# A change to a kernel

A Trainium2 kernel in raw Bass. Each change is traced through the code before it is run; then its result is given, and at the end why.

## The inputs

From the reference program:

~~~python
kernel_name = 'mk_lm_tower_d1_tok_ids512_r4_37d9fa'
~~~

The reference program's inputs, by name, type and shape:

~~~text
x: int32 [8, 1024]
L0_tok_emb_2: float32 [25000, 128]
L0_tok_emb_3: float32 [25000, 128]
L0_tok_emb_4: float32 [25000, 128]
L0_tok_proj_w: float32 [128, 384]
L0_tok_proj_b: float32 [128]
L0_attn_dw: float32 [128, 128, 3]
L0_attn_db: float32 [128]
L0_attn_wq_cr: float32 [128, 128]
L0_attn_bq_cr: float32 [128]
L0_attn_wk_cr: float32 [128, 128]
L0_attn_bk_cr: float32 [128]
L0_attn_wv_cr: float32 [128, 128]
L0_attn_bv_cr: float32 [128]
L0_attn_ln_cr_g: float32 [128]
L0_attn_ln_cr_b: float32 [128]
L0_attn_wq_d: float32 [128, 128]
L0_attn_bq_d: float32 [128]
L0_attn_wk_d: float32 [128, 128]
L0_attn_bk_d: float32 [128]
L0_attn_wv_d: float32 [128, 128]
L0_attn_bv_d: float32 [128]
L0_attn_ln_d_g: float32 [128]
L0_attn_ln_d_b: float32 [128]
L0_attn_wq_c: float32 [128, 128]
L0_attn_bq_c: float32 [128]
L0_attn_wk_c: float32 [128, 128]
L0_attn_bk_c: float32 [128]
L0_attn_wv_c: float32 [128, 128]
L0_attn_bv_c: float32 [128]
L0_attn_ln_c_g: float32 [128]
L0_attn_ln_c_b: float32 [128]
L0_attn_temp: float32 []
L0_attn_gw: float32 [3, 384]
L0_attn_gb: float32 [3]
L0_ffn_W_router: float32 [128, 32]
L0_ffn_b_router: float32 [32]
L0_ffn_W_up: float32 [8, 128, 341]
L0_ffn_b_up: float32 [8, 341]
L0_ffn_W_down: float32 [32, 341, 128]
L0_ffn_b_down: float32 [32, 128]
~~~

## The kernel

This version passes the check below. Parts that the changes do not touch are left out, as marked.

~~~python
from contextlib import ExitStack
import concourse.bass as bass
from concourse import mybir
ALU = mybir.AluOpType
ACT = mybir.ActivationFunctionType
AX_X = mybir.AxisListType.X
F32 = mybir.dt.float32
F32R = mybir.dt.float32r
BF16 = mybir.dt.bfloat16
I32 = mybir.dt.int32
F16 = mybir.dt.float16
B, S, C = 8, 1024, 128
P = 128
NT = S // P
TOK = B * S
TT = TOK // P
# ... lines 17 to 19 left out
NE, GROUP = 32, 4
# ... lines 21 to 24 left out
TOPK = TOK // NE
HALVES = TOPK // P
# ... lines 27 to 34 left out
EH = NE // SHARES
CHUNKS = P // EH
SPLIT = 576
# ... lines 38 to 41 left out
for _name, _width in (("conv", 3 * C), ("k_d", C), ("qk_c", 2 * C), ("v_d", VW), ("v_c", VW), ("k_cr", C), ("v_cr", VW)):
    WCOL[_name] = (_at, _at + _width)
    _at += _width
WSPLIT = _at
for _name, _width in (("v_nat", 3 * C), ("q_cr", C), ("q_d", C), ("proj", 3 * C), ("router", NE)):
    WCOL[_name] = (_at, _at + _width)
    _at += _width
WALL = _at
COL = dict(db=0, bq_cr=1, bk_cr=2, bq_d=3, bk_d=4, ln_g=5, ln_b=8, bv=11, gw=14)
NCOL = 23
ROW, _at = {}, 0
for _name, _width in (("proj_b", C), ("bqk_c", 2 * C), ("bv", 3 * C), ("ln_g", 3 * C), ("ln_b", 3 * C),
                      ("b_router", NE), ("gb", 3), ("temp", 1)):
    ROW[_name] = (_at, _at + _width)
    _at += _width
NROW = _at
CON, _at = {}, 0
for _name, _width in (("ident", P), ("same", P), ("upto", P), ("after", P), ("pair", P), ("pair_below", P),
                      ("below", P), ("slot", TOPK),
                      ("slotcol", HALVES), ("slotmid", HALVES)):
    CON[_name] = (_at, _at + _width)
    _at += _width
NCON = _at
NEAR = 2 * P
WHO = dict(gram="av", xT="av", qk_raw="v", down="av", k_d="av", k_cr="av", q_c="av", k_c="av",
           v_cr="v", v_dc="v", x2T="a", route="v", probT="a")
AHEAD_OF_LOOP = """gram0 gram1 gram2 gram3 gram4 gram5 xT0 k_d0 gram6 gram7 v_dc0 gram8 qk_raw0 qk_raw1 v_dc1 v_dc2 v_dc3
    xT1 qk_raw2 qk_raw3 k_d1 down0 k_cr0 v_cr0 v_cr1"""
FIRST = ("v_dc4 v_dc5 | v_dc6 v_dc7", "k_c0 k_c1 | q_c0", "gram0+ | ", "| gram1+", "| gram2+", "q_c1 | gram3+",
         "| gram4+", "gram5+ |", "gram6+ |", "| gram7+", "xT0+ | gram8+", "k_d0+ | qk_raw0+", "qk_raw1+ | v_dc0+",
         "| gram0++", "xT1+ |", "k_d1+ | qk_raw2+", "down0+ | qk_raw3+", "k_cr0+ | gram1++", "| v_cr0+",
         "v_cr1+ | v_dc1+", "k_c0+ | gram2++", "k_c1+ | v_dc2+ v_dc3+", "x2T0 q_c0+ | v_dc4+ gram3++",
         "route0 | v_dc5+ gram4++")
SECOND = ("v_dc6 | v_dc7", "| gram5+", "| q_c1", "xT0+ |", "gram6+ | v_dc0+", "k_d0+ | v_dc1+",
          "gram7+ | v_dc2+", "qk_raw0+ | v_dc3+", "| gram8+", "x2T1- | qk_raw1+", "| route1-", "| gram0++", "xT1+ |",
          "k_d1+ | qk_raw2+", "down0+ | qk_raw3+", "k_cr0+ | gram1++", "| v_cr0+", "| gram2++",
          "k_c0+ | v_cr1+", "k_c1+ | v_dc4+", "q_c0+ | gram3++", "gram4++ | v_dc5+", "x2T0 | v_dc6+", "gram5++ v_dc7+ | route0")
STEADY = ("| xT0+", "q_c1 | ", "k_d0+ | v_dc0+", "gram6+ | v_dc1+", "qk_raw0+ | v_dc2+", "gram7+ | v_dc3+",
          "qk_raw1+ |", "gram8+ |", "|", "x2T1- |", "xT1+ | route1-", "k_d1+ | qk_raw2+", "down0+ | qk_raw3+",
# ... lines 81 to 87 stand in the diff
N = B * UNITS
TAIL = 14
ITEMS = [named(word, 0) for word in AHEAD_OF_LOOP.split()]
PRE = len(ITEMS)
BANK = [k % 4 for k in range(PRE)]
PLACED = {}
for _b in range(B + 1):
    for _i, _line in enumerate(DRAIN if _b == B else LAST if _b == B - 1 else FIRST if _b == 0 else SECOND if _b == 1 else STEADY):
        for _where, _part in enumerate(_line.split("|")):
            _kept = [n for n in (named(word, _b) for word in _part.split()) if 0 <= n[1] < B]
            PLACED[_b * UNITS + _i, _where] = range(len(ITEMS), len(ITEMS) + len(_kept))
            ITEMS += _kept
AT = {item: k for k, item in enumerate(ITEMS)}
SLOT_OF = {ITEMS[k]: s for (s, _), ks in PLACED.items() for k in ks}
A_COUNT, V_COUNT = [0], [0]
for _name, _s, _j in ITEMS:
    A_COUNT.append(A_COUNT[-1] + ("a" in WHO[_name] and (_name, _j) != ("gram", NT)))
    V_COUNT.append(V_COUNT[-1] + ("v" in WHO[_name] and (_name, _j) != ("gram", 0)))
def a_done(*item):
    return A_COUNT[AT[item] + 1]
def v_done(*item):
    return V_COUNT[AT[item] + 1]
def routed(s, j):
    return range(*((0, 4), (4, 7 if s == B - 1 else 8), (7, 8))[j])
def items_at(s):
    return (*PLACED.get((s, 0), ()), *PLACED.get((s, 1), ()))
PARTS = NT * (2 * BR - 1)
def part(i, half=None):
    t, br = i // BR, i % BR
    return t * (2 * BR - 1) + max(2 * br - 1, 0) + ((1 if br else 0) if half is None else half) + 1
UNIT_LONG = 4.9
USED_AT = dict(first=1.5, half0=2.2, half1=2.6, second=4.8)
HELD = dict(item=2.7, half=1.7)
BEFORE, TURNED_ON, _last, _free = {}, {}, {BANK[k]: k for k in range(PRE)}, [0.0, 0.0, 0.0]
for k in range(4, PRE):
    BEFORE[k] = k - 4
for _s in range(N + TAIL):
    _turns = [(_s - 1, half) for half in range(2 if (_s - 1) % BR else 1)] if 0 <= _s - 1 < N else []
    _users = [(k, "first") for k in PLACED.get((_s, 0), ())] + [(_turn, f"half{_turn[1]}") for _turn in _turns]
# ... lines 127 to 136 left out
def build_program(nc, x_tok, emb, weights, cols, rows, consts, cand_bits, w_up, b_up, w_down, out):
    table = nc.dram_tensor("token_table", (TOK, XW), F32, kind="Internal").ap()
    with ExitStack() as ctx:
        def sb(name, shape, dt=F32):
            return ctx.enter_context(nc.sbuf_tensor(name, shape, dt))
        def sem(name):
            return ctx.enter_context(nc.semaphore(name))
        attn = ExitStack()
        def asb(name, shape, dt=F32):
            return attn.enter_context(nc.sbuf_tensor(name, shape, dt))
        scores = ctx.enter_context(nc.psum_tensor("scores", [P, 4 * 512], F32))
        turned = ctx.enter_context(nc.psum_tensor("turned", [P, 2 * 512], F32))
        mixed = ctx.enter_context(nc.psum_tensor("mixed", [P, 2 * 512], F32))
# ... lines 150 to 156 left out
        probT = v12_0[:].rearrange("p t i c -> p (t i c)")[:, 0:SHARES * TT // CHUNKS * P]
# ... lines 158 to 283 left out
        u_ok = sem("u_ok")
        z_g = sem("z_g")
        h1_ok = sem("h1_ok")
        st2_ok = sem("st2_ok")
        mv2_ok = sem("mv2_ok")
        ve2_ok = sem("ve2_ok")
        pow2_ok = sem("pow2_ok")
        rstd2_ok = sem("rstd2_ok")
        x2_ok = sem("x2_ok")
        route_v = sem("route_v")
        route_e = sem("route_e")
        prob_ok = sem("prob_ok")
        h1_stored = [sem(f"h1_stored{j}") for j in range(2)]
        row_stored = [sem(f"row_stored{j}") for j in range(2)]
        def W(name, a=0, n=None):
            lo, hi = WCOL[name]
            return w[:, lo + a:(lo + a + n if n else hi)]
        def split(name, a=0, n=None):
            lo, hi = WCOL[name]
            hi = lo + a + n if n else hi
            return w_hi[:, lo + a:hi], w_lo[:, lo + a:hi]
        def R(name):
            return row[:, ROW[name][0]:ROW[name][1]]
        ident = con[:, 0:P]
        def xP_half(x, half):
            return x[:].rearrange("p (w c) -> p w c", w=2)[:, :, half * 256:(half + 1) * 256]
        def by_parity(x):
            return x.rearrange("p (i w) -> p w i", w=2)
        def gramT_of(t):
            return gramT[:, 0 if t == 0 else 3 if t == NT - 1 else 1 + t % 2]
        def bank(k):
            return scores[:, (k % 4) * 512:(k % 4 + 1) * 512]
        def shared_bank(j):
            return (turned[:, 512:1024], mixed[:, 512:1024], turned[:, 0:512], mixed[:, 0:512])[j]
        folded = bank(0)[:, C:4 * C]
        col_means = bank(3)[:, C:C + 2]
        qk_means = bank(1)[:, C:3 * C]
        v_means = bank(2)[:, C:C + 2 * VW]
        def item_bank(k):
# ... lines 323 to 329 stand in the diff
            xf = x_tok.rearrange("b (t p) -> (b t) p", p=P)
            sp.wait_ge(setup_g, 1)
            sp.dma_start(xwi[:, 2:P + 2], xf).then_inc(tok_loaded, 16)
            sp.dma_start(xwi[1:TT, 0:2], xf[0:TT - 1, P - 2:P]).then_inc(tok_loaded, 16)
            sp.dma_start(xwi[0:TT - 1, P + 2:P + 3], xf[1:TT, 0:1], allow_slow_non_contiguous=True).then_inc(tok_loaded, 16)
            sp.dma_start(con[:], consts[:, 0:NEAR]).then_inc(con_in, 16)
            sp.dma_start(row[:], rows).then_inc(loaded, 16)
            sp.dma_start(col[:], cols).then_inc(loaded, 16)
            sp.dma_start(w[:], weights).then_inc(loaded, 16)
            sp.dma_start(bits_i[:], cand_bits[0]).then_inc(bits_in, 16)
            sp.dma_start(bits_x[:], cand_bits[1]).then_inc(bits_in, 16)
            for b in range(B):
                for half in range(2):
                    t = b * NT + half * 4
                    sp.wait_ge(h1_ok, t + 4)
                    sp.dma_start(tokens_out[:, t:t + 4, :], h1[:, half * 4:half * 4 + 4, :]).then_inc(h1_stored[half], 16)
                    sp.wait_ge(prob_ok, b * 2 + half + (1 if t + 4 < TT else 2))
                    sp.dma_start(table_out[:, t:t + 4, :], trow[:, half * 4:half * 4 + 4, :]).then_inc(row_stored[half], 16)
        @block.tensor
        def _(pe):
            def product(dst, lhs, rhs, first_one=True, last_one=True):
                pe.matmul(dst, lhs[0], rhs[0], start=first_one, stop=False)
                pe.matmul(dst, lhs[0], rhs[1], start=False, stop=False)
                return pe.matmul(dst, lhs[1], rhs[0], start=False, stop=last_one)
            def setup():
                pe.wait_ge(con_in, 16)
                for g in range(3):
                    pe.wait_ge(ids_ready, g + 1)
                    pe.transpose(shared_bank(g)[:, 0:TT], hashed[:, g, (1 if g < 2 else 0):(1 if g < 2 else 0) + P],
                                 ident[0:TT, 0:TT]).then_inc(ids_turned, 1)
                pe.wait_ge(loaded, 48)
                pe.wait_ge(setup_g, 7)
                pe.wait_ge(setup_v, 3)
                pe.matmul(bank(0)[:, 0:9], mean_w[:], gate_w[:], start=True, stop=True).then_inc(setup_t, 1)
                pe.wait_ge(setup_v, 7)
                for i in range(BR):
                    pe.matmul(bank(1)[:, 3 * i:3 * i + 3], W("v_nat", i * C, C), gate_w[:, 3 * i:3 * i + 3],
                              start=True, stop=True)
                for i in range(BR):
# ... lines 369 to 375 left out
                for i, name in enumerate(("cr", "d")):
# ... lines 377 to 402 left out
            def gram_item(s, j, dst):
# ... lines 404 to 408 left out
                if j < NT:
                    pe.wait_ge(gathered[j % 4], (s * (NT // 4) + j // 4 + 1) * (3 * 16))
                    for g in range(3):
                        last = pe.transpose(dst[:, g * P:(g + 1) * P], gram[:, j % 4, g, :], ident)
                return last
            def xT_item(s, half, dst):
                pe.wait_ge(x_ready, s * NT + half * 4 + 4)
                for j in range(4):
                    last = pe.transpose(dst[:, j * P:(j + 1) * P], xn[:, half * 4 + j, :], ident)
# ... lines 418 to 424 left out
            def down_item(s, dst):
                pe.wait_ge(xP_a, s * 2 + 2)
                pe.wait_ge(xP_v, s * 2 + 2)
                for tap, at in enumerate((XODD - 1, 0, XODD)):
# ... lines 429 to 448 left out
            def cos_item(which, s, half, dst):
                pe.wait_ge(qk_ready, s * 2 + half + 1)
                for j in range(4):
                    last = pe.transpose(dst[:, j * P:(j + 1) * P], qk_raw[:, half * 4 + j, which * C:(which + 1) * C], ident)
                return last
            def x2T_item(s, j, dst):
                pe.wait_ge(x2_ok, s * NT + routed(s, j)[-1] + 1)
                for i, t in enumerate(routed(s, j)):
                    last = pe.transpose(dst[:, i * P:(i + 1) * P], trow[:, t, 0:C], ident)
                return last
            def route_item(s, j, dst):
                pe.wait_ge(item_a, a_done("x2T", s, j))
                for i, t in enumerate(routed(s, j)):
# ... lines 462 to 464 left out
            def probT_item(j, dst):
                blocks = range(j * 2, min(j * 2 + 2, TT // CHUNKS - 1))
                pe.wait_ge(route_v, (blocks[-1] + 1) * 10)
                for h in range(SHARES):
                    for i, u in enumerate(blocks):
                        at = (h * len(blocks) + i) * P
                        last = pe.transpose(dst[:, at:at + P],
                                            prob[:, h, u * CHUNKS:(u + 1) * CHUNKS, :].rearrange("p c e -> p (c e)"), ident)
# ... lines 473 to 519 left out
            def turn(n, half):
# ... lines 521 to 524 left out
                for j in range(4):
                    last = pe.transpose(dst[:, j * P:(j + 1) * P], probs[:, n % 2, half * 512 + j * P:half * 512 + (j + 1) * P], ident)
# ... lines 527 to 570 left out
        @block.vector
        def _(dve):
            def setup():
# ... lines 574 to 578 left out
                for i in range(BR):
                    step(dve.tensor_scalar(gate_w[:, 3 * i:3 * i + 3], col[:, COL["gw"] + 3 * i:COL["gw"] + 3 * i + 3],
                                           col[:, COL["ln_g"] + i:COL["ln_g"] + i + 1], None, ALU.mult))
# ... lines 582 to 592 left out
                for i, name in enumerate(("q_cr", "q_d")):
# ... lines 594 to 599 left out
                for i, name in enumerate(("q_cr", "q_d")):
                    last = dve.tensor_scalar(W(name), W(name), float(C), q_shift[:, i:i + 1], ALU.mult, ALU.add)
# ... lines 602 to 606 left out
                for i, name in enumerate(("v_cr", "v_d", "v_c")):
# ... lines 608 to 612 left out
                step(dve.tensor_scalar(v_mean[:], v_mean[:], 1.0 / C, None, ALU.mult))
                dve.wait_ge(setup_v, 13)
                for i, name in enumerate(("v_cr", "v_d", "v_c")):
# ... lines 616 to 619 left out
                for i, name in enumerate(("v_cr", "v_d", "v_c")):
# ... lines 621 to 627 left out
                for i, name in enumerate(("k_cr", "k_d")):
                    dve.tensor_scalar(W(name), folded[:, i * C:(i + 1) * C], SCALE / C, None, ALU.mult)
                step(dve.tensor_scalar(col[:, COL["bk_cr"]:COL["bk_d"] + 1:2], folded[:, 2 * C:2 * C + 2], SCALE / C, None, ALU.mult))
# ... lines 631 to 634 left out
            def without_means():
                dve.wait_ge(setup_t, 4)
                for at, mean in ((col[:, COL["db"]:COL["db"] + 1], col_means[:, 0:1]),
                                 (col[:, COL["bk_d"]:COL["bk_d"] + 1], col_means[:, 1:2]),
                                 (R("bqk_c"), qk_means), (bias_row[:, VW:3 * VW], v_means)):
                    last = dve.scalar_tensor_tensor(out=at, in0=mean, scalar=-float(C), in1=at, op0=ALU.mult, op1=ALU.add)
                last.then_inc(weights_ready, 1)
            def hashes():
# ... lines 643 to 649 left out
                def modulo(v, quot, quot_i):
                    step(dve.tensor_scalar(quot, v, 1.0 / VOCAB, None, ALU.mult))
                    step(dve.tensor_copy(quot_i, quot))
                    step(dve.tensor_copy(quot, quot_i))
                    step(dve.scalar_tensor_tensor(out=v, in0=quot, scalar=-float(VOCAB), in1=v,
                                                  op0=ALU.mult, op1=ALU.add))
                    step(dve.tensor_scalar(quot, v, 0.0, float(VOCAB), ALU.is_lt, ALU.mult))
                    step(dve.tensor_tensor(v, v, quot, ALU.add))
                    step(dve.tensor_scalar(quot, v, float(VOCAB), -float(VOCAB), ALU.is_ge, ALU.mult))
                    step(dve.tensor_tensor(v, v, quot, ALU.add))
                def longer(g, size):
                    step(dve.scalar_tensor_tensor(out=hashed[:, g, 0:size], in0=(hashed[:, g - 1, 0:size] if g else xw[:, 0:size]),
                                                  scalar=64.0, in1=xw[:, g + 1:g + 1 + size], op0=ALU.mult, op1=ALU.add))
# ... lines 663 to 665 left out
                for g, size in enumerate((P + 1, P + 1, P)):
# ... lines 667 to 698 left out
            def cos_scale(s):
# ... lines 700 to 702 left out
                dve.tensor_scalar(inv_norm[:, 0:2 * NT:2], inv_norm[:, 0:2 * NT:2], inv_temp[:, 0:1], None,
                                  ALU.mult).then_inc(norm_v, 1)
                dve.wait_ge(norm_v, s * 2 + 2)
                for half in range(2):
                    part_qk = qk_raw[:, half * 4:half * 4 + 4, :].rearrange("p t (w c) -> p (t w) c", c=C)
                    dve.tensor_tensor(part_qk, part_qk, inv_norm[:, half * 8:half * 8 + 8].unsqueeze(2).to_broadcast([P, 8, C]),
                                      ALU.mult).then_inc(qk_ready, 1)
# ... lines 710 to 721 left out
            def route_probs(s, j):
# ... lines 723 to 729 left out
                dve.tensor_tensor(prob[:, :, s * NT + t0:s * NT + t0 + m, :].rearrange("p h t e -> p t h e"),
                                  r_exp[:, 0:m, :].rearrange("p t (h e) -> p t h e", e=EH),
                                  r_inv[:, 0:m].unsqueeze(2).unsqueeze(3).to_broadcast([P, m, SHARES, EH]), ALU.mult).then_inc(route_v, 1)
                dve.tensor_tensor(trow[:, t0:t0 + m, C:XW], r_exp[:, 0:m, :], inverse, ALU.mult).then_inc(prob_ok, 1)
# ... lines 734 to 768 left out
            def output(n):
# ... lines 770 to 772 left out
                dve.tensor_tensor(o[:, t % 4, br, 0:C + 3], mixed[:, 0:C + 3], gain[:, br, 0:C + 3], ALU.mult).then_inc(o_ok, 1)
# ... lines 774 to 780 left out
            def tile_gate_logits(n):
                m = n % 2
                dve.wait_ge(rstd_ok, n + 1)
                dve.tensor_tensor(logit9[:, m, :, 0:BR], o[:, n % 4, :, C:C + 3].rearrange("p i g -> p g i"),
                                  rstd[:, m, :].unsqueeze(1).to_broadcast([P, 3, BR]), ALU.mult).then_inc(logit_c, 1)
# ... lines 786 to 789 left out
            def tile_gate(n):
# ... lines 791 to 794 left out
                dve.scalar_tensor_tensor(out=gate_r[:, m, :], in0=gate_e[:, m, :], scalar=gate_inv[:, m:m + 1],
                                         in1=rstd[:, m, :], op0=ALU.mult, op1=ALU.mult).then_inc(gate_r_ok, 1)
                dve.tensor_scalar(gate[:, m, :], gate_e[:, m, :], gate_inv[:, m:m + 1], None, ALU.mult).then_inc(scale_ok, 1)
# ... lines 798 to 801 left out
                for br in range(BR):
                    if br:
                        dve.wait_ge(u_part, n * (BR - 1) + br)
                    last = dve.scalar_tensor_tensor(out=u[:, m, br, :], in0=o[:, n % 4, br, 0:C], scalar=gate_r[:, m, br:br + 1],
                                                    in1=u[:, m, br - 1, :] if br else h[:, (b % 2) * NT + t, :],
                                                    op0=ALU.mult, op1=ALU.add)
# ... lines 808 to 848 left out
        @block.scalar
        def _(act):
            def high(k, dst, src, bias=0.0):
                act.wait_ge(item_full, k + 1)
                act.activation(dst, src, ACT.Identity, bias=bias).then_inc(item_a, 1)
            def gram_copy(k, t):
                act.wait_ge(item_full, k + 1)
                src, dst = item_bank(k)[:, 0:3 * P].rearrange("p (g t) -> p g t", t=P), gramT_of(t)
                for g0, g1, at in (((0, 2, slice(1, P)), (2, 3, slice(2, P))) if t == 0 else
                                   ((0, 1, slice(0, P)), (1, 3, slice(0, P - 1))) if t == NT - 1 else
                                   ((0, 3, slice(0, P)),)):
                    last = act.activation(dst[:, g0:g1, at], src[:, g0:g1, at], ACT.Identity)
# ... lines 861 to 868 left out
            def evict(k):
# ... lines 870 to 873 left out
                elif name == "xT":
# ... lines 875 to 878 left out
                    act.activation(xP_half(xP_hi, j), by_parity(xT_hi[s % 2][:, at]), ACT.Identity).then_inc(xP_a, 1)
# ... lines 880 to 887 left out
                elif name == "x2T":
                    tiles = routed(s, j)
                    act.wait_ge(item_full, k + 1)
                    act.activation(x2T[:, tiles[0] % 4 * P:(tiles[-1] % 4 + 1) * P], item_bank(k)[:, 0:len(tiles) * P],
                                   ACT.Identity).then_inc(item_a, 1)
                elif name == "probT":
                    m = min(2, TT // CHUNKS - 1 - j * 2) * P
                    act.wait_ge(item_full, k + 1)
                    act.wait_ge(pv_done, (B - 1) * UNITS)
                    act.activation(probT.rearrange("p (h c) -> p h c", h=SHARES)[:, :, j * 2 * P:j * 2 * P + m],
                                   item_bank(k)[:, 0:SHARES * m].rearrange("p (h c) -> p h c", h=SHARES),
                                   ACT.Identity).then_inc(item_a, 1)
# ... lines 900 to 918 left out
            def keep_turned(n, half):
# ... lines 920 to 923 left out
                act.activation(pT[:, n % 2, half * 512:half * 512 + 512], shared_bank(TURNED_ON[n, half]), ACT.Identity).then_inc(pT_ok, 1)
            def normalise(s, half):
                act.wait_ge(ln1_rstd, s * 2 + half + 1)
                for t in range(half * 4, half * 4 + 4):
                    act.activation(xn[:, t, :], h[:, (s % 2) * NT + t, :], ACT.Identity, bias=shift1[:, t:t + 1],
                                   scale=rstd1[:, t:t + 1]).then_inc(x_ready, 1)
            def tile_x2(n):
# ... lines 931 to 934 left out
                act.activation(trow[:, t, 0:C], h1[:, t, :], ACT.Identity, bias=shift2[:, m:m + 1],
                               scale=rstd2[:, m:m + 1]).then_inc(x2_ok, 1)
            act.wait_ge(setup_g, 4)
            act.activation(warm_up[:], m_half[:, 0:1], ACT.Identity)
# ... lines 939 to 977 left out
        @block.gpsimd
        def _(pool):
# ... lines 980 to 990 left out
            def token_rstd(s, half):
# ... lines 992 to 995 left out
                pool.tensor_scalar(move, mv1[:, half * 4:half * 4 + 4, 0], -1.0, None, ALU.mult)
# ... lines 997 to 1000 left out
                pool.tensor_tensor(move, move, part, ALU.mult).then_inc(ln1_rstd, 1)
# ... lines 1002 to 1007 left out
            def tile_rstd(n):
# ... lines 1009 to 1011 left out
                pool.tensor_tensor(sum_sq[:, m, :], s, s, ALU.mult).then_inc(rstd_g, 1)
                pool.wait_ge(rstd_g, n * 3 + 1)
                pool.nop(nofuse=True)
                pool.tensor_scalar(var_eps[:, m, :], sum_sq[:, m, :], LN_EPS, None, ALU.mult).then_inc(rstd_g, 1)
# ... lines 1016 to 1020 left out
            def tile_sum(n):
                m, t, b = n % 2, n % NT, n // NT
                pool.wait_ge(scale_ok, n + 1)
                pool.tensor_tensor(zb[:, m, :, :], R("ln_b").rearrange("p (i c) -> p i c", c=C),
                                   gate[:, m, :].unsqueeze(2).to_broadcast([P, BR, C]), ALU.mult).then_inc(z_g, 1)
# ... lines 1026 to 1033 left out
            def tile_rstd2(n):
# ... lines 1035 to 1038 left out
                pool.tensor_scalar(shift2[:, m:m + 1], mv2[:, m, 0:1], -1.0, None, ALU.mult)
# ... lines 1040 to 1043 left out
                pool.tensor_tensor(shift2[:, m:m + 1], shift2[:, m:m + 1], rstd2[:, m:m + 1], ALU.mult).then_inc(rstd2_ok, 1)
# ... lines 1045 to 1086 left out
        first_part.__exit__(None, None, None)
        attn.close()
        experts(nc, ctx, consts, con, prob, probT, (bits_i, bits_x, bits_in), (*h1_stored, *row_stored), scores, turned, mixed, table,
                w_up, b_up, w_down, out)
def experts(nc, ctx, consts, con, prob, probT, bits, stored, scores, turned, mixed, table, w_up, b_up, w_down, out):
    CT = TT // CHUNKS
# ... lines 1093 to 1096 left out
    OUT_OF_REACH = 2.0 * TOK
    def sb(name, shape, dt=F32):
        return ctx.enter_context(nc.sbuf_tensor(name, shape, dt))
    def sem(name):
        return ctx.enter_context(nc.semaphore(name))
    far = sb("far", [P, NCON - NEAR])
    far_in = sem("far_in")
    def K(name):
        lo, hi = CON[name]
        return con[:, lo:hi] if hi <= NEAR else far[:, lo - NEAR:hi - NEAR]
    ident = K("ident")
    less_one = sb("less_one", [P, P], F16)
    less_two = sb("less_two", [P, P], F16)
    fours = sb("fours", [NE + 1, P], F16)
    limits = sb("limits", [NE + 1, 2], F16)
    bits_i, bits_x, bits_in = bits
    odd = sb("odd", [P, SHARES, CT * P - SPLIT])
    below = sb("below", [P, CT * P], BF16)
    below_a = sb("below_a", [P, CT * P - SPLIT], BF16)
# ... lines 1116 to 1122 left out
    upto_bf = sb("upto_bf", [P, P], BF16)
    after_bf = sb("after_bf", [P, P], BF16)
    below_bf = sb("below_bf", [P, P], BF16)
    slot_bf = sb("slot_bf", [P, TOPK], BF16)
# ... lines 1127 to 1129 left out
    far_down = sb("far_down", [P, P], BF16)
    pair_bf = sb("pair_bf", [P, P], BF16)
    pair_below_bf = sb("pair_below_bf", [P, P], BF16)
# ... lines 1133 to 1135 left out
    before = sb("before", [TT, NE])
    reached = sb("reached", [TT, NE, TOPK], BF16)
# ... lines 1138 to 1149 left out
    xT = sb("xT", [P, 2, TOPK])
    hid = sb("hid", [FP, 2, FC, TOPK])
    yw = sb("yw", [P, EB, HALVES, C])
    less_ok = sem("less_ok")
    limits_set = sem("limits_set")
    prob_turned = sem("prob_turned")
    prob_copied = sem("prob_copied")
    made = sem("made")
# ... lines 1158 to 1187 left out
    x_in = [sem(f"x_in{j}") for j in range(XB)]
    xt_t = sem("xt_t")
    xt_v = sem("xt_v")
    up_t = sem("up_t")
    hid_a = sem("hid_a")
    down_t = sem("down_t")
    y_v = sem("y_v")
    added = sem("added")
    ones_set = sem("ones_set")
    rows_out = out.rearrange("b s c -> (b s) c")
    def lap(e, buffers):
        return (e // buffers + 1) * 16
    rank_bank, down_bank = mixed[:, 512:1024], mixed[:, 0:512]
    up_bank = scores[:, 1024:2048]
    TRIPLES = [range(0, 1)] + [range(e, min(e + 3, NE)) for e in range(1, NE, 3)]
    FIRST_TRIPLES = 3
    TRIPLE_AT = {0: 3, 3: 4, 6: 5, 11: 6, 14: 7, 16: 8, 18: 9, 21: 10, 24: 11}
    PLACE_BANK = (2, 3, 0, 1, 0)
    IN_LOOP = {1: 2, 10: 3, 13: 4}
    ROUNDS = 3
    UNREAD_TO = 14
    def rounds_of(e):
        return range(min(e * ROUNDS, BITS), min((e + 1) * ROUNDS, BITS))
    def total_at(h):
        return (turned[:, 0:1], turned[:, 400:401])[h]
    def thr_at(h):
        return (turned[:, 512:512 + EH], turned[:, 404:404 + EH])[h]
    def place_bank(g):
        return scores[:, PLACE_BANK[g] * 512:PLACE_BANK[g] * 512 + (GROUP_AT[g + 1] - GROUP_AT[g]) * TT]
    def group_of(e):
        return sum(e >= at for at in GROUP_AT[1:])
    def pairs(g):
        return range(GROUP_AT[g] // PAIR, GROUP_AT[g + 1] // PAIR)
    def pair_columns(mask, j):
        return mask[:, j * PAIR:(j + 1) * PAIR, :].rearrange("p e t -> p (e t)")
    def group_columns(mask, g):
        return mask[:, GROUP_AT[g]:GROUP_AT[g + 1], :].rearrange("p e t -> p (e t)")
    def row_bank(half):
        return turned[:, half * 512:(half + 1) * 512]
# ... lines 1227 to 1233 stand in the diff
        sp.dma_start(bup[:], b_up.rearrange("p g c -> p (g c)")).then_inc(bup_in, 16)
        def load_up(g):
            if g >= 2:
                sp.wait_ge(up_t, (g - 1) * GROUP)
            sp.dma_start(wu[:, g % 2, :], w_up[g, :, :]).then_inc(wu_in[g % 2], 16)
        def load_down(e):
            if e >= EB:
                sp.wait_ge(down_t, e - EB + 1)
            sp.dma_start(wd[:, e % EB, :, :], w_down[e, :, :].rearrange("(c p) h -> p c h", p=FP)).then_inc(wd_in[e % EB], 16)
        for e in range(NE):
            if e % GROUP == 0:
                load_up(e // GROUP)
            load_down(e)
    @block.tensor
    def _(pe):
        for h in range(SHARES):
            last = pe.transpose(scores[:, h * P:(h + 1) * P],
                                prob[:, h, (CT - 1) * CHUNKS:CT * CHUNKS, :].rearrange("p c e -> p (c e)"), ident)
        last.then_inc(prob_turned, 1)
        pe.wait_ge(less_ok, 2)
        pe.wait_ge(limits_set, 2)
        def total(h, k):
            pe.wait_ge(cand_ok[h], k + 1)
            if h > 0:
                pe.wait_ge(counted[h], k + 1)
            pe.matmul(total_at(h), fours[:], limits[:, 0:1], start=True, stop=False)
            pe.wait_ge(counted_a[h], k + 1)
            pe.matmul(total_at(h), less_one[:], count_a[:, h:h + 1], start=False, stop=False)
            pe.wait_ge(counted[h], k + 1)
            pe.matmul(total_at(h), less_two[:], count[:, h:h + 1], start=False, stop=True).then_inc(totalled[h], 1)
        def unread(n, bank):
            for _ in range(n):
                pe.matmul(scores[:, bank * 512:bank * 512 + TOPK], ones_bf[:], slot_bf[:], start=True, stop=True)
        def total_last(h):
            pe.wait_ge(cand_ok[h], BITS)
            pe.wait_ge(counted[h], BITS)
            pe.matmul(total_at(h), fours[:], limits[:, 1:2], start=True, stop=False)
            pe.matmul(total_at(h), less_one[:], count[:, h:h + 1], start=False, stop=True).then_inc(totalled[h], 1)
        def thresholds(h):
            pe.wait_ge(cand_ok[h], BITS + 1)
            pe.transpose(thr_at(h), cand[0:EH, h:h + 1].bitcast(F32).to_broadcast([EH, P]), ident[0:EH, 0:EH]
# ... lines 1275 to 1289 left out
        pe.wait_ge(made, 7)
# ... lines 1291 to 1306 left out
        def places_within(g):
# ... lines 1308 to 1310 left out
            pe.matmul(place_bank(g), far_down[:], group_columns(over, g), start=True, stop=False)
            pe.matmul(place_bank(g), upto_bf[:], group_columns(tie, g), start=False, stop=False)
        def places_before(g):
            pe.wait_ge(sums_a, g + 1)
            for i, j in enumerate(pairs(g)):
                at = place_bank(g)[:, i * P:(i + 1) * P]
                pe.matmul(at, tile_sums[:, 0, j:j + 1].to_broadcast([P, P]), pair_bf[:], start=False, stop=False)
                last = pe.matmul(at, tile_sums[:, 1, j:j + 1].to_broadcast([P, P]), pair_below_bf[:], start=False,
                                 stop=(j == pairs(g)[-1]))
            last.then_inc(place_t, 1)
        def rank(g):
# ... lines 1322 to 1324 left out
            for i, e in enumerate(TRIPLES[g]):
                dst = rank_bank[0:TT, i * P:(i + 1) * P]
                pe.matmul(dst, chosen[:, e, 1:TT + 1], upto_bf[:], start=True, stop=False)
                last = pe.matmul(dst, chosen[:, e, 0:TT], after_bf[:], start=False, stop=True)
            last.then_inc(rank_t, 1)
        def rows_before(g):
            e0, e1 = TRIPLES[g][0], TRIPLES[g][-1] + 1
            pe.wait_ge(rank_a, g + 1)
            pe.matmul(rank_bank[0:TT, 3 * P:3 * P + e1 - e0], below_bf[0:TT, 0:TT], ranks[:, e0:e1, P - 1],
                      start=True, stop=True).then_inc(before_t, 1)
        def rows(g):
            pe.wait_ge(reached_ok, TRIPLES[g][-1] + 1)
            for half in range(HALVES):
                if g >= 1:
                    pe.wait_ge((row_v, row_a)[half], g)
                for i, e in enumerate(TRIPLES[g]):
# ... lines 1341 to 1343 left out
        def turn(e):
# ... lines 1345 to 1349 left out
            for half in range(HALVES):
                last = pe.transpose(scores[:, (e % 2) * 512 + half * P:(e % 2) * 512 + (half + 1) * P],
                                    xg[:, e % XB, half, 0:C], ident)
            last.then_inc(xt_t, 1)
        def up(e):
# ... lines 1355 to 1362 left out
            for c in range(FC):
                n = FP if c < FC - 1 else FP - 1
                last = pe.matmul(up_bank[0:n, c * TOPK:(c + 1) * TOPK], wu[:, g % 2, c * FP:c * FP + n],
# ... lines 1366 to 1394 left out
        places_within(1)
        places_before(1)
        pe.wait_ge(ones_set, 2)
        unread(4, 1)
        rank(2)
        unread(2, 1)
        rows_before(2)
        turn(0)
        unread(2, 1)
        rows(2)
        up(0)
        turn(1)
        for e in range(NE):
            down(e)
            totals(rounds_of(e)[0:1])
            if e in TRIPLE_AT:
                rank(TRIPLE_AT[e])
            if e + 1 < NE:
                up(e + 1)
            if e in TRIPLE_AT:
                rows_before(TRIPLE_AT[e])
            totals(rounds_of(e)[1:2])
            if e + 2 < NE:
                turn(e + 2)
            if e in IN_LOOP:
                sums(IN_LOOP[e])
            if e in TRIPLE_AT:
                if rounds_of(e):
                    pe.wait_ge(cand_ok[1], rounds_of(e)[1] + 2)
                rows(TRIPLE_AT[e])
            if e in IN_LOOP:
                places_within(IN_LOOP[e])
                places_before(IN_LOOP[e])
            elif e < UNREAD_TO:
                unread(8 if e in TRIPLE_AT else 4, (e + 1) % 2)
            totals(rounds_of(e)[2:])
    @block.vector
    def _(dve):
        DONE, HC = (CT - 1) * P, CT * P
        for h in range(SHARES):
# ... lines 1435 to 1445 stand in the diff
        dve.wait_ge(bits_in, 32)
        def count_bit(h, k, tokens):
            dve.wait_ge(cand_ok[h], k + 1)
            dve.tensor_scalar(below[:, 0:tokens], probT[:, h * HC:h * HC + tokens], cand[:, h:h + 1].bitcast(F32), None,
                              ALU.is_lt, ALU.add, accum_out=count[:, h:h + 1]).then_inc(counted[h], 1)
        def settle_bit(h, k):
            dve.tensor_tensor(if_kept[:], cand[:, h:h + 1], bits_i[:, bass.ds(k + 1, 1)], ALU.bitwise_or).then_inc(both_ok[h], 1)
            dve.tensor_tensor(if_dropped[:], cand[:, h:h + 1], bits_x[:, bass.ds(k, 1)], ALU.bitwise_xor).then_inc(both_ok[h], 1)
            dve.wait_ge(both_ok[h], k * 2 + 2)
            dve.wait_ge(totalled[h], k + 1)
            dve.scalar_tensor_tensor(out=cand[:, h:h + 1].bitcast(F32), in0=total_at(h), scalar=if_dropped[:].bitcast(F32),
                                     in1=if_kept[:].bitcast(F32), op0=ALU.max, op1=ALU.min).then_inc(cand_ok[h], 1)
        def keep_thresholds(h):
            dve.wait_ge(thr_t, h + 1)
            dve.tensor_copy(thr[:, h * EH:(h + 1) * EH], thr_at(h)).then_inc(thr_v, 1)
        def later_count(ks):
            for k in ks:
                count_bit(1, k, SPLIT if k < BITS - 1 else HC)
        def later_settle(ks):
            for k in ks:
                settle_bit(1, k)
                if k == BITS - 1:
                    keep_thresholds(1)
        with dve.Fori(0, (BITS - 1) // STEP) as g:
            for j in range(STEP):
                count_bit(0, g * STEP + j, SPLIT)
                settle_bit(0, g * STEP + j)
        for k in range((BITS - 1) // STEP * STEP, BITS - 1):
            count_bit(0, k, SPLIT)
            settle_bit(0, k)
        dve.wait_ge(prob_copied, 1)
        count_bit(0, BITS - 1, HC)
        settle_bit(0, BITS - 1)
        keep_thresholds(0)
        def compare(mask, g, op):
            e0, e1 = GROUP_AT[g], GROUP_AT[g + 1]
            h = e0 // EH
            dve.wait_ge(thr_v, h + 1)
            return dve.tensor_tensor(mask[:, e0:e1, :], prob[:, h, :, e0 - h * EH:e1 - h * EH].rearrange("p t e -> p e t"),
                                     thr[:, e0:e1].unsqueeze(2).to_broadcast([P, e1 - e0, TT]), op)
# ... lines 1486 to 1493 left out
        def choose(g):
# ... lines 1495 to 1499 left out
            dve.scalar_tensor_tensor(out=chosen[:, e0:e1, 1:TT + 1], in0=place_bank(g).rearrange("p (e t) -> p e t", t=TT),
                                     scalar=float(TOPK), in1=reach_bf[:, e0:e1, :], op0=ALU.is_le, op1=ALU.mult
# ... lines 1502 to 1507 left out
        def reach(g):
# ... lines 1509 to 1512 left out
            for e in TRIPLES[g]:
                dve.tensor_scalar(reached[:, e, :], slot_bf[0:TT, :], before[:, e:e + 1], None,
                                  ALU.is_gt).then_inc(reached_ok, 1)
        dve.wait_ge(far_in, 16)
        def find_rows(g):
            e0, e1, m = TRIPLES[g][0], TRIPLES[g][-1] + 1, len(TRIPLES[g])
            dve.wait_ge(row_t, HALVES * g + 1)
            for i, e in enumerate(TRIPLES[g]):
                k = e * HALVES
                dve.tensor_scalar(less[:, k, :], row_bank(0)[:, i * RW:i * RW + P],
                                  K("slotcol")[:, 0:1], None, ALU.is_lt, ALU.add, accum_out=n_less[:, k:k + 1])
# ... lines 1524 to 1529 left out
            dve.tensor_scalar(second, second, 0.5, P / 2.0, ALU.mult, ALU.add)
            at = slice(e0 * HALVES, e1 * HALVES)
            dve.tensor_scalar(slot_f[:, at], tile_no[:, at], float(P), -float(P), ALU.mult, ALU.add).then_inc(slots_v, 1)
# ... lines 1533 to 1540 left out
        def copy_x(e):
# ... lines 1542 to 1544 left out
            dve.tensor_copy(xT[:, e % 2, :], scores[:, (e % 2) * 512:(e % 2) * 512 + TOPK]).then_inc(xt_v, 1)
        def weigh(e):
# ... lines 1547 to 1549 left out
            for half in range(HALVES):
                last = dve.tensor_scalar(yw[:, e % EB, half, :],
                                         down_bank[:, half * C:(half + 1) * C],
                                         xg[:, e % XB, half, C + e:C + e + 1], None, ALU.mult)
# ... lines 1554 to 1559 left out
        dve.tensor_scalar(odd[:, 1, :].bitcast(I32), probT[:, HC + SPLIT:2 * HC].bitcast(I32), 1, None, ALU.bitwise_or
                          ).then_inc(odd_later, 1)
        for e in range(NE):
            first, second, third = (rounds_of(e)[j:j + 1] for j in range(ROUNDS))
            later_count(first)
            weigh(e)
            later_settle(first)
            later_count(second)
            if e in TRIPLE_AT:
                reach(TRIPLE_AT[e])
            later_settle(second)
            if e + 2 < NE:
                copy_x(e + 2)
            if e in TRIPLE_AT:
                find_rows(TRIPLE_AT[e])
            later_count(third)
            if e in IN_LOOP:
                choose(IN_LOOP[e])
            later_settle(third)
            if e > 0 and e + 1 in IN_LOOP:
                find_over(IN_LOOP[e + 1])
                find_ties(IN_LOOP[e + 1])
    @block.scalar
    def _(act):
        act.activation(less_one[:], K("same"), ACT.Identity, scale=-4.0).then_inc(less_ok, 1)
        act.activation(less_two[:], K("same"), ACT.Identity, scale=-8.0).then_inc(less_ok, 1)
        act.wait_ge(odd_ok, 2)
        act.activation(probT.rearrange("p (h c) -> p h c", h=SHARES)[:, :, (CT - 1) * P:],
                       scores[:, 0:SHARES * P].rearrange("p (h c) -> p h c", h=SHARES), ACT.Identity).then_inc(prob_copied, 1)
        def count_bit(h, k):
            act.wait_ge(cand_ok[h], k + 1)
            act.activation(below_a[:], odd[:, h, :], ACT.Sign, bias=cand[:, h:h + 1].bitcast(F32), scale=-1.0,
                           accum_out=count_a[:, h:h + 1]).then_inc(counted_a[h], 1)
        def later_count(ks):
            for k in ks:
                if k < BITS - 1:
                    count_bit(1, k)
        with act.Fori(0, BITS - 1) as k:
            count_bit(0, k)
# ... lines 1599 to 1611 stand in the diff
            at = slice(pairs(g)[0], pairs(g)[-1] + 1)
            act.activation(tile_sums[:, :, at], down_bank[:, 0:2 * NE // PAIR].rearrange("t (m j) -> t m j", m=2)[:, :, at],
                           ACT.Identity).then_inc(sums_a, 1)
        def keep_ranks(g):
            e0, e1 = TRIPLES[g][0], TRIPLES[g][-1] + 1
            act.wait_ge(rank_t, g + 1)
            act.activation(ranks[:, e0:e1, 0:P], rank_bank[0:TT, 0:(e1 - e0) * P].rearrange("p (e t) -> p e t", t=P),
                           ACT.Identity).then_inc(rank_a, 1)
        def find_rows(g):
            e0, e1, m = TRIPLES[g][0], TRIPLES[g][-1] + 1, len(TRIPLES[g])
            act.wait_ge(row_t, HALVES * g + 2)
            for i, e in enumerate(TRIPLES[g]):
                k = e * HALVES + 1
                act.activation(less[:, k, :], row_bank(1)[:, i * RW:i * RW + P], ACT.Sign,
                               bias=K("slotmid")[:, 1:2], scale=-1.0, accum_out=n_less[:, k:k + 1])
            at = slice(e0 * HALVES + 1, (e1 - 1) * HALVES + 2, HALVES)
            act.activation(tile_no[:, at], row_bank(1)[:, 0:m * RW].rearrange("p (i r) -> p i r", r=RW)[:, :, P],
                           ACT.Identity).then_inc(row_a, 1)
        def silu(e):
            act.wait_ge(up_t, e + 1)
            if e >= 2:
                act.wait_ge(down_t, e - 1)
            for c in range(FC):
                n = FP if c < FC - 1 else FP - 1
                k = e // GROUP * FC + c
                last = act.activation(hid[0:n, e % 2, c, :], up_bank[0:n, c * TOPK:(c + 1) * TOPK], ACT.Silu,
                                      bias=bup[0:n, k:k + 1])
            last.then_inc(hid_a, 1)
        keep_sums(0)
        keep_ranks(0)
        find_rows(0)
        keep_ranks(1)
        keep_sums(1)
        find_rows(1)
        keep_ranks(2)
        find_rows(2)
        act.wait_ge(ones_set, 2)
        silu(0)
        act.wait_ge(odd_later, 1)
        for e in range(NE):
            later_count(rounds_of(e)[0:1])
            if e in TRIPLE_AT:
                keep_ranks(TRIPLE_AT[e])
            later_count(rounds_of(e)[1:2])
            if e + 1 < NE:
                silu(e + 1)
            if e in IN_LOOP:
                keep_sums(IN_LOOP[e])
            if e in TRIPLE_AT:
                find_rows(TRIPLE_AT[e])
# ... lines 1662 to 1667 stand in the diff
        pool.memset(ranks[:, :, P + 1:RW], 0.0).then_inc(made_g, 1)
# ... lines 1669 to 1674 stand in the diff
            if e >= XB:
                pool.wait_ge(y_v, e - XB + 1)
            for half in range(HALVES):
                k = e * HALVES + half
                pool.indirect_dma_start(xg[:, e % XB, half, :], None, table,
                                        bass.IndirectOffsetOnAxis(ap=slots[:, k:k + 1], axis=0)).then_inc(x_in[e % XB], 16)
        def scatter(e):
            if e >= 1:
                pool.wait_ge(added, e * 32)
            pool.wait_ge(y_v, e + 1)
            for half in range(HALVES):
                k = e * HALVES + half
                pool.indirect_dma_start(rows_out, bass.IndirectOffsetOnAxis(ap=slots[:, k:k + 1], axis=0),
                                        yw[:, e % EB, half, :], None, compute_op=ALU.add).then_inc(added, 16)
        for kept in stored:
            pool.wait_ge(kept, 16 * B)
        for e in range(AHEAD):
            gather(e)
        for e in range(NE):
            if e + AHEAD < NE:
                gather(e + AHEAD)
            scatter(e)
        pool.wait_ge(added, NE * 32)
def kernel(**inputs):
    import numpy as np
    import concourse.bacc as bacc
    from concourse.bass_utils import run_bass_kernel_spmd
    g = {k: np.ascontiguousarray(v) for k, v in inputs.items()}
    def a(name):
        return g["L0_attn_" + name]
    zero3 = np.zeros((C, VW - C), np.float32)
    parts = [a("dw").transpose(1, 2, 0).reshape(C, 3 * C), a("wk_d"), a("wq_c").T, a("wk_c").T, a("wv_d").T, zero3,
             a("wv_c").T, zero3, a("wk_cr"), a("wv_cr").T, zero3]
    parts += [a(f"wv_{br}") for br in ("cr", "d", "c")]
    parts += [a("wq_cr"), a("wq_d")]
    parts += [g["L0_tok_proj_w"].reshape(C, 3, C).transpose(2, 1, 0).reshape(C, 3 * C)]
    parts += [g["L0_ffn_W_router"]]
    weights = np.ascontiguousarray(np.concatenate(parts, axis=1))
    gw = a("gw").reshape(3, 3, C).transpose(2, 1, 0).reshape(C, 9)
    cols = np.ascontiguousarray(np.concatenate(
# ... lines 1715 to 1722 left out
    consts = np.ascontiguousarray(np.concatenate([
        np.eye(P), (i[:, None] % EH) == (i[None, :] % EH), i[:, None] <= i[None, :], i[:, None] > i[None, :],
        i[:, None] // TT == i[None, :] // TT, (i[:, None] // TT == i[None, :] // TT) & (i[:, None] < i[None, :]),
        i[:, None] < i[None, :], np.broadcast_to(np.arange(1, TOPK + 1), (P, TOPK)),
# ... lines 1727 to 1744 left out
~~~

## The check

Each version is built for the chip and then run in the instruction-level simulator with its race detector on. The run must end, and the outputs must be finite and agree with the reference within bounds. A version can fail by a data race, a semaphore race, a deadlock, NaN or inf, wrong values, a read of memory that it has not written, or a refusal by the build. The simulator fills memory that was never written with NaN and refuses most reads of bytes that still belong to an earlier tile.

## Change 1, to the kernel above

~~~diff
--- before.py
+++ after.py
@@ -81,7 +81,7 @@
           "k_cr0+ | ", "| v_cr0+", "v_cr1+ | gram0++", "k_c0+ | gram1++", "k_c1+ | v_dc4+", "q_c0+ | gram2++",
           "gram3++ | v_dc5+", "gram4++ | v_dc6+", "x2T0 | v_dc7+", "gram5++ | route0", "|")
 LAST = tuple(line + extra for line, extra in zip(STEADY, ("",) * 4 + (" probT0", "", " probT1", "", " probT2") + ("",) * 15))
-DRAIN = ("|", "|", "|", "probT3- |", "|", "x2T1- |", "route1- |", "|", "x2T2- |", "route2- |")
+DRAIN = ("|", "|", "|", "probT3- |", "|", "x2T1- |", "| route1-", "|", "x2T2- |", "route2- |")
 def named(word, b):
     bare = word.rstrip("+-")
     return bare[:-1], b + word.count("+") - word.count("-"), int(bare[-1])
@@ -323,7 +323,7 @@
             return shared_bank(BANK[k])
         tokens_out = out.rearrange("b (t p) c -> p (b t) c", p=P)
         table_out = table.rearrange("(t p) x -> p t x", p=P)
-        first_part = nc.Block()
+        first_part = nc.Block(no_gpsimd_drain=True)
         block = first_part.__enter__()
         @block.sync
         def _(sp):
@@ -1227,7 +1227,7 @@
     def triple_of(e):
         return (e + 2) // 3
     ctx.enter_context(nc.allow_low_precision(reason="counts are whole numbers of at most 2048, which float16 holds exactly"))
-    block = ctx.enter_context(nc.Block())
+    block = ctx.enter_context(nc.Block(no_gpsimd_drain=True))
     @block.sync
     def _(sp):
         sp.dma_start(far[:], consts[:, NEAR:NCON]).then_inc(far_in, 16)
@@ -1435,11 +1435,6 @@
             dve.memset(cand[:, h:h + 1], 1 << (BITS - 1)).then_inc(cand_ok[h], 1)
         dve.tensor_scalar(odd[:, 0, 0:DONE - SPLIT].bitcast(I32), probT[:, SPLIT:DONE].bitcast(I32), 1, None, ALU.bitwise_or
                           ).then_inc(odd_ok, 1)
-        dve.memset(fours[:], 4.0).then_inc(limits_set, 1)
-        for j, limit in enumerate((2 * (TOK - TOPK) - CHUNKS * (HC - SPLIT), TOK - TOPK)):
-            dve.memset(limits[0:NE, j:j + 1], limit / NE)
-            last = dve.memset(limits[NE:NE + 1, j:j + 1], 0.5)
-        last.then_inc(limits_set, 1)
         dve.wait_ge(prob_turned, 1)
         dve.tensor_scalar(odd[:, 0, DONE - SPLIT:].bitcast(I32), scores[:, 0:P].bitcast(I32), 1, None, ALU.bitwise_or
                           ).then_inc(odd_ok, 1)
@@ -1599,13 +1594,6 @@
         act.wait_ge(bup_in, 16)
         act.activation(warm[:], bup[:, 0:1], ACT.Silu)
         act.wait_ge(far_in, 16)
-        act.activation(upto_bf[:], K("upto"), ACT.Identity).then_inc(made, 1)
-        act.activation(after_bf[:], K("after"), ACT.Identity).then_inc(made, 1)
-        act.activation(below_bf[:], K("below"), ACT.Identity).then_inc(made, 1)
-        act.activation(slot_bf[:], K("slot"), ACT.Identity).then_inc(made, 1)
-        act.activation(far_down[:], ident, ACT.Identity, scale=-OUT_OF_REACH).then_inc(made, 1)
-        act.activation(pair_bf[:], K("pair"), ACT.Identity).then_inc(made, 1)
-        act.activation(pair_below_bf[:], K("pair_below"), ACT.Identity).then_inc(made, 1)
         act.wait_ge(made_g, 1)
         def keep_sums(g):
             act.wait_ge(sums_t, g + 1)
@@ -1662,6 +1650,13 @@
             later_count(rounds_of(e)[2:])
     @block.gpsimd
     def _(pool):
+        for j, limit in enumerate((2 * (TOK - TOPK) - CHUNKS * (CT * P - SPLIT), TOK - TOPK)):
+            pool.memset(limits[0:NE, j:j + 1], limit / NE)
+            last = pool.memset(limits[NE:NE + 1, j:j + 1], 0.5)
+        last.then_inc(limits_set, 1)
+        pool.wait_ge(limits_set, 1)
+        pool.memset(fours[:], 4.0).then_inc(limits_set, 1)
+        pool.wait_ge(limits_set, 2)
         pool.memset(ones_bf[:], 1.0)
         pool.memset(chosen[:, :, 0:1], 0.0)
         pool.memset(ranks[:, :, P:P + 1], 1.0)
@@ -1669,6 +1664,11 @@
         pool.wait_ge(made_g, 1)
         for j in range(2):
             pool.memset(hid[96:FP, j, FC - 1, :], 1.0).then_inc(ones_set, 1)
+        pool.wait_ge(far_in, 16)
+        for copy, name in ((upto_bf, "upto"), (after_bf, "after"), (below_bf, "below"), (slot_bf, "slot"), (pair_bf, "pair"),
+                           (pair_below_bf, "pair_below")):
+            pool.tensor_copy(copy[:], K(name)).then_inc(made, 1)
+        pool.tensor_scalar(far_down[:], ident, -OUT_OF_REACH, None, ALU.mult).then_inc(made, 1)
         def gather(e):
             if e == 0 or triple_of(e) != triple_of(e - 1):
                 pool.wait_ge(slots_ok, triple_of(e) + 1)
~~~

### Trace

1. The hunks, in order.
- H1: `route1-` in `DRAIN` line 6 moves from place 0 to place 1; touches `PLACED`, `BANK`, `BEFORE`, `item_bank`.
- H2: the first `nc.Block` gets `no_gpsimd_drain=True`.
- H3: the experts `nc.Block` gets the same flag.
- H4: the VectorE memsets of `fours` and `limits` go, with two increments of `limits_set`.
- H5: seven ScalarE copies into bf16 tiles go, with seven increments of `made`.
- H6: GpSimd gains the memsets of `limits` and `fours`, two increments of `limits_set` and two waits on it.
- H7: GpSimd gains `wait_ge(far_in, 16)`, six `tensor_copy`, one `tensor_scalar` into `far_down`, seven increments of `made`.

2. H1, order of items. The old line `"route1- |"` splits into parts `route1-` and empty; the new line splits into empty and `route1-`. With `_b = 8`, `named` gives `("route", 7, 1)` in both versions. It is the only item of its line, so it is appended to `ITEMS` at the same index. `AT`, `A_COUNT`, `V_COUNT` and `SLOT_OF` (which holds the slot, not the place) are unchanged. `items_at` returns places 0 and 1 together, so it yields the same list.

3. H1, dependence. Does `route` still follow its `x2T`? `x2T1-` sits in line 5, `route1-` in line 6, and `route_item` holds `pe.wait_ge(item_a, a_done("x2T", s, j))`. Moving later within the slot keeps it ahead of `x2T2-` in line 8. That copy writes `x2T` columns `7 % 4 * P` = 384 to 512, while `routed(7, 1)` = tiles 4 to 6 uses columns 0 to 384, so these are disjoint. The bank is chosen by the loop over `_users`, which distinguishes `"first"` (1.5) from `"second"` (4.8) and fills `BEFORE` and `TURNED_ON`. The rest of that loop is left out. `SECOND` line 10 and `STEADY` line 10 already carry `route1-` in place 1, so the form is one the allocator computes rather than a hand-set constant. No printed count is broken.

4. H4 and H6, values. The old limit used `HC - SPLIT` with `HC = CT * P`; the new one writes `CT * P - SPLIT`. It is the same expression, and `CT` is defined at the top of `experts`, so it is in scope. `TOK - TOPK` = 8192 − 256 = 7936, and 7936/32 = 248 in both versions. The partitions are 0 to 31 and 32 (`NE:NE + 1`), as before; partition 32 starts a quadrant. All targets are SBUF fp16, which GpSimd can write.

5. H6, semaphore `limits_set`. Sequence on GpSimd: four memsets, the last with +1 (value 1); wait for 1; memset of `fours`, +1 (value 2); wait for 2. TensorE holds `pe.wait_ge(limits_set, 2)` before `total`. Only value 2 meets it, and the total remains two increments. Does the increment on the last memset cover the three before it? The Trainium skill, "GPSIMD Engine Reference", states that each core starts the next instruction after finishing its share of the current one, and that an instruction completes when all eight cores report done. The fourth memset therefore completes after every core has passed the first three. The four memsets write disjoint cells. Both operands are settled at value 2.

6. H4, waits lost. The removed block holds no wait. Its neighbours are the `odd` write from `probT` and `dve.wait_ge(prob_turned, 1)`; neither touches `fours` or `limits`. `cand` is still guarded by `cand_ok`.

7. H5, waits lost. The removed lines hold no wait; `act.wait_ge(far_in, 16)` stays, so `K("slotmid")` in ScalarE's `find_rows` is still covered. Did `made` order anything besides the seven tiles? Before, `pe.wait_ge(made, 7)` also told TensorE that ScalarE had passed `warm` and its loop of `count_bit(0, k)`. TensorE's `total` already waits `counted_a[h]` to k+1 for each bit. The `probT` copy out of `scores[:, 0:SHARES * P]` signals `prob_copied`, and precedes `count_bit` on ScalarE; VectorE waits on it before `count_bit(0, BITS - 1, HC)`, whose `counted[0]` TensorE's `total_last` awaits. So later TensorE writes to `scores` banks remain behind that read through a chain that does not use `made`.

8. H7, sources and count. `upto`, `after`, `pair`, `pair_below`, `below` and `slot` end beyond `NEAR` = 256 (`upto` spans 256 to 384), so `K` reads `far`, closed by the new `pool.wait_ge(far_in, 16)`. `slot` is 256 wide, matching `slot_bf` `[P, TOPK]`. `ident` is `con[:, 0:128]`, loaded in the first block under `con_in`, ahead of the block boundary. Six plus one increments give 7, and TensorE waits for exactly 7. `-OUT_OF_REACH` = −16384 is exact in bf16. All operands are SBUF.

9. H7, other readers. `slot_bf` is also read on VectorE in `reach`: `dve.tensor_scalar(reached[:, e, :], slot_bf[0:TT, :], before[:, e:e + 1], ...)`. `before` derives from `rows_before`, which TensorE issues after `pe.wait_ge(made, 7)`, so the write of `slot_bf` reaches VectorE through `before_t`. The wait lines of `reach` (1509 to 1512) are left out. `unread` reads `slot_bf` and `ones_bf` behind `made` 7. Neighbours on GpSimd: the `hid` memsets before, `gather(0)` after; neither shares bytes with the copies. A cycle is excluded: `far_in` depends only on SyncE's first DMA, and all copies are issued before GpSimd waits on `slots_ok`.

10. H2, the boundary. `attn.close()` frees SBUF that `experts` reallocates, and the new GpSimd memsets run first in the block. Is GpSimd work of the first block still in flight? Its printed results signal `ln1_rstd`, `rstd_g`, `z_g`, `rstd2_ok`, which other engines consume; its gathers are awaited by `pe.wait_ge(gathered[j % 4], ...)` up to s = 7. The SyncE stores are awaited by `pool.wait_ge(kept, 16 * B)`. The Trainium skill does not say what the flag omits. If the omitted drain is the only thing ordering earlier GpSimd reads (for instance of `gate`, `mv2`) against new writes into reused bytes, a race arises; each such last instruction likely carries an increment that another engine awaits before the block ends, which would order it. Lines 1045 to 1086 are left out.

11. H3, kernel end. The final line `pool.wait_ge(added, NE * 32)` = 1024 covers 32 experts × 2 halves × 16, so every scatter into `out` has landed before GpSimd ends.

12. Weighing. No printed line shows a fault: counts on `limits_set` (2) and `made` (7) match, values are unchanged, operands are legal. The riskiest new access is the first GpSimd memset into reused SBUF after the undrained boundary, closed by the consumed increments of step 10; next is the bank of the moved `route` item, guarded by the computed `BEFORE`. A data race there is possible but not shown. The forecast is a pass.

Verdict before the run: it passes the check (chance of passing: 77 in 100).

### Result

The version failed with a data race.

~~~text
RaceCondition: Serialization hazard (Pool instruction with Q7 core 0 writing SBUF partitions 96-111 then Pool instruction with Q7 core 6 writing SBUF partitions 96-111): the earlier instruction is Pool instruction #1066 and engine Pool is only synchronized with Pool instructions through #1064 when the current instruction issues; two Q7 cores both reading, or both writing, the same 16 SBUF partitions at the same time can corrupt data and hang the Pool engine (seen on trn2 hardware). Make the Pool engine wait for the earlier instruction's completion before it issues the current one.
Earlier instruction:
I-18748 :  PL Memset out=[dt.float32@hid_set+148736:[[1536, 18], [1, 256]]] mode=Const constant=1065353216  update:S[ones_set]++1
Current instruction:
I-18750 :  PL TensorCopy wait:S[far_in]>=16 out=[dt.bfloat16@upto_bf_set:[[128, 128], [1, 128]]] in=[dt.float32@far_set:[[900, 128], [1, 128]]]  update:S[made]++1
~~~

## Trying a fix

Step 9 of the trace compares only bytes; this fault is about cores. The message's earlier instruction, I-18748 (Pool #1066), is a memset of `hid[96:FP, j, FC - 1, :]`: 18 partitions from 96. Q7 cores are counted from the operand's start partition, so core 0 writes 96-111. The current one, I-18750, is the first new `tensor_copy`, into `upto_bf` from partition 0, so core 6 writes 96-111. Its only wait is `far_in`, a DMA's semaphore; Pool is synchronized with itself only through #1064. H7 put the copies there. The repair must wait for both `hid` memsets, whose increments total 2 on `ones_set`, before the first copy. H6's like change of start, `limits[NE:NE + 1]` at 32 before `fours` at 0, already has its wait; the `limits` memsets with different starts use disjoint groups of 16.

~~~diff
--- before.py
+++ after.py
@@ -1665,4 +1665,5 @@
         for j in range(2):
             pool.memset(hid[96:FP, j, FC - 1, :], 1.0).then_inc(ones_set, 1)
+        pool.wait_ge(ones_set, 2)
         pool.wait_ge(far_in, 16)
         for copy, name in ((upto_bf, "upto"), (after_bf, "after"), (below_bf, "below"), (slot_bf, "slot"), (pair_bf, "pair"),
~~~

The wait for `ones_set` 2 needs both `hid` memsets complete, so core 0 has left partitions 96-111 before core 6 enters them. All seven new writes start at partition 0 and share one core mapping. No increment is added, and Pool issues both memsets before it waits, so no count or cycle changes. The remaining risk is a second fault behind this one, in ScalarE's lost ordering through `made` or in the undrained block ends; a pass is likely. Chance of passing: 85 in 100.

The patched version passed the check.

The run confirms that holding the first copy for both `hid` memsets removes the race, and that nothing behind it fails the check; the patched version was not run on a chip. The patch cures the fault. It gives up the overlap of these memsets with the first copy and keeps every hunk, though no run tested H1 to H5 alone. The printed Pool code shows no other place to mend.

## Why change 1 failed

The rule comes from the message: two Q7 cores must not both read, or both write, the same 16 SBUF partitions at once, whatever the bytes. The Trainium skill, "GPSIMD Engine Reference", agrees that consecutive Pool instructions are no barrier between cores.

In the kernel before the change, the printed lines put only waits and indirect DMAs after the `hid` memsets on Pool, so no Pool compute write followed them.

The trace in hindsight. Step 9 stood on the faulty pair and closed it: "the `hid` memsets before, `gather(0)` after; neither shares bytes with the copies". It assumed that disjoint bytes suffice between consecutive Pool instructions, although step 5 cited the page that warns that they are no barrier between cores.

The printed code showed the pattern. `pool.wait_ge(made_g, 1)` stands directly before the memsets that start at partition 96. The change itself places `pool.wait_ge(limits_set, 1)` before `fours`, a tile with other bytes. Step 5 listed that wait without asking its purpose. No such wait followed the `hid` memsets.

Step 12's "No printed line shows a fault" is therefore false. Step 10's claim that another engine awaits each last increment rests on left-out lines: the only printed wait on `rstd_g` is Pool's own, and none on `z_g` or `rstd2_ok` is printed.

Step 12 ranked the undrained boundary and the `route` bank as riskiest. The patched version keeps both, and the check did not object to either. The counts (2, 7, 248, 1024) recount correctly.

To carry over. When compute instructions are added to the GpSimd queue, compare the start partitions of each one's operands with those of the Pool compute instructions around it that no wait on the earlier one's completion separates from it. Where two operands, both read or both written, reach the same 16 partitions through different cores, as with starts at 96 and at 0 in either order, look for a wait on the earlier instruction's completion, even if the tiles share no bytes.
